# A change to a kernel

A Trainium2 kernel in Tile for eight cores. Each change is traced through the code before it is run; then its result is given, and at the end why.

## The kernel

This version passes the check below. Lines that stand in the diff are not repeated here, as marked.

~~~python
from concourse import mybir, masks
import concourse.bass as bass
F32 = mybir.dt.float32
BF = mybir.dt.bfloat16
I16 = mybir.dt.int16
U16 = mybir.dt.uint16
I8 = mybir.dt.int8
ALU = mybir.AluOpType
AF = mybir.ActivationFunctionType
AX = mybir.AxisListType.X
AXY = mybir.AxisListType.XY
CORES = ("core_a", "core_b", "hbm")
GROUPS = [list(range(8))]
NEG = -1e30
def input_shard_spec():
    return {
        "x": (CORES, None, None, None),
        "txt": (CORES, None, None),
        "L0_attn_Wqkv": (CORES, None),
        "L0_attn_Wproj": (CORES, None),
        "L0_ffn_w_gate": (CORES, None),
        "L0_ffn_w_up": (CORES, None),
        "L0_ffn_w_down": (CORES, None),
    }
def kernel(tc, ins, outs):
    nc = tc.nc
    with tc.sbuf_pool(name="sb", bufs=1) as sb, tc.psum_pool(name="ps", bufs=1) as pp:
        _body(tc, nc, sb, pp, ins, outs[0])
def _body(tc, nc, sb, pp, ins, out):
    V, A, G, PE = nc.vector, nc.scalar, nc.gpsimd, nc.tensor
# ... lines 31 to 37 stand in the diff
            inc = cc.remote_dma_broadcast_einops(dst, src, remote_sem=recv, repeat=pat)
# ... lines 39 to 75 stand in the diff
    V.memset(meanb[:], 1.0 / 256.0)
    onesf = st("onesf", [4, 128])
# ... lines 78 to 104 stand in the diff
    V.memset(eps_p[:], 1e-5)
    def allmax(m, k, tag):
        pt = ps()
        PE.transpose(pt[0:k, 0:128], m, idf[:])
        loc = st(f"am_l{tag}", [k, 1])
        V.tensor_reduce(loc[:], pt[0:k, 0:128], axis=AX, op=ALU.max)
        rem = st(f"am_r{tag}", [k, 8, 1])
        gather(rem[:], loc[:], "R p f -> S p R f")
        pb = ps()
        if k == 1:
            PE.matmul(pb[:, 0:8], onesf[0:1, :], rem[:].rearrange("p r f -> p (r f)"), start=True, stop=True)
        else:
            rm = st(f"am_m{tag}", [k, k, 8])
            V.tensor_tensor(rm[:], rem[:].rearrange("p r f -> p f r").to_broadcast([k, k, 8]),
                            idf[0:k, 0:k].unsqueeze(2).to_broadcast([k, k, 8]), ALU.mult)
            PE.matmul(pb[:, 0:8 * k], onesf[0:k, :], rm[:].rearrange("p a r -> p (a r)"), start=True, stop=True)
        res = st(f"am_o{tag}", [128, k])
        V.tensor_reduce(res[:], pb[:, 0:8 * k].rearrange("p (a r) -> p a r", r=8), axis=AX, op=ALU.max)
        return res
    def scale_of(mx, k, qmax, floor, tag):
        s = st(f"sc_{tag}", [128, k])
        V.tensor_scalar(s[:], mx[:], 1.0 / qmax, floor, ALU.mult, ALU.max)
# ... lines 127 to 231 stand in the diff
    V.tensor_copy(cen[:, 0:2], dd[:])
    V.tensor_copy(cen[:, 2:4], b2)
    pm = ps()
    for ct in range(2):
        PE.matmul(pm[:, 0:2], meanf[:], cen[:].rearrange("p (a c) -> p c a", c=2)[:, ct], start=ct == 0, stop=ct == 1)
    mb2 = st("mb2", [128, 2])
    V.tensor_copy(mb2[:], pm[:, 0:2])
    dc = st("dc", [128, 2])
    V.tensor_scalar(dc[:], dd[:], mb2[:, 0:1], None, ALU.subtract)
    b2c = st("b2c", [128, 2])
    V.tensor_scalar(b2c[:], b2, mb2[:, 1:2], None, ALU.subtract)
    svec = st("svec", [128, 4, 2])
    V.tensor_scalar(svec[:, 0], g2, 1.0 / 256, None, ALU.mult)
    V.tensor_tensor(svec[:, 1], svec[:, 0], g2, ALU.mult)
    V.scalar_tensor_tensor(svec[:, 2], svec[:, 0], 2.0, b2c[:], ALU.mult, ALU.mult)
    V.tensor_tensor(svec[:, 3], b2c[:], b2c[:], ALU.mult)
    sv_b = st("sv_b", [128, 3, 2], BF)
    V.tensor_copy(sv_b[:], svec[:, 0:3])
    pk0 = ps()
# ... lines 251 to 469 stand in the diff
    V.tensor_reduce(m4[:], mm[:], axis=AX, op=ALU.max)
    mx4 = allmax(m4[:], 4, "g")
    s4, i4 = scale_of(mx4, 4, 32767.0, 1e-12, "g")
    hs = st("hs", [128, 1])
    V.tensor_scalar(hs[:], s4[:, 0:1], 0.5, None, ALU.mult)
    c1 = st("c1", [128, 1])
# ... lines 476 to 481 stand in the diff
    su = st("su", [128, 6, 272], U16)
# ... lines 483 to 488 stand in the diff
        A.mul(uq[:, t], UP[:, t], i4[:, 1:2])
# ... lines 490 to 506 stand in the diff
~~~

## The check

Each version is built for the chip and then run in the instruction-level simulator with its race detector on. The run must end, and the outputs must be finite and agree with the reference within bounds. A version can fail by a data race, a semaphore race, a deadlock, NaN or inf, wrong values, a read of memory that it has not written, or a refusal by the build. The simulator fills memory that was never written with NaN and refuses most reads of bytes that still belong to an earlier tile. Tile gives a tile its slot at its first write; tiles of one tag take their slots in the order in which the code first writes them, while other ready work may be reordered; a deadlock over slots is found when the kernel is built. The race detector takes semaphore waits and drains, with what follows from them, as order. Queue order serves between TensorE's matmuls and transposes, except in the row-tile case below; on another engine it does not order a compute instruction's write after an earlier compute instruction's read, whatever the distance. It also counts as data races, when nothing orders them, two engines on one PSUM bank and 32-partition quadrant, reads included; two matmuls from different row tiles of one tiling mode into one bank and quadrant; and two Pool instructions in which different Q7 cores both read or both write the same 16 partitions, the cores being counted from each operand's start partition. A wait on an engine's compute instruction covers its earlier compute instructions. Most reads of SBUF or PSUM bytes last written under another tensor's name are refused, padding included.

## Change 1, to the kernel above

~~~diff
--- before.py
+++ after.py
@@ -31,7 +31,9 @@
     def st(name, shape, dt=F32):
         return sb.tile(shape, dt, name=name)
     def ps(name="ps", dt=F32):
-        return pp.tile([128, 512 if dt == F32 else 1024], dt, name=name, tag="ps", bufs=8)
+        return pp.tile([128, 512 if dt == F32 else 1024], dt, name=name, tag="ps", bufs=5)
+    def psS(name="psS"):
+        return pp.tile([128, 512], F32, name=name, tag="psS", bufs=3)
     def gather(dst, src, pat):
         with tc.collective(replica_groups=GROUPS, shared_outs=[dst], sems=1) as cc:
             (recv,) = cc.sems
@@ -39,37 +41,52 @@
             cc.wait_inc(recv, inc, acquire=[dst])
     x = ins["x"]
     X32 = st("X32", [32, 72, 96], BF)
+    X32v = X32[:].rearrange("(p s) n w -> s p n w", s=2)
     xv = x.rearrange("b c (h p) w -> p (b c h) w", p=16)
-    nc.sync.dma_start(out=X32[0:16], in_=xv)
-    nc.sync.dma_start(out=X32[16:32, :, 0:88], in_=xv[:, :, 8:96])
     W = st("W", [96, 8, 256], BF)
-    Wv = ins["L0_tok_W_mlp"].rearrange("(p s j c) d -> c s p j d", p=16, s=2, j=8)
-    for c in range(3):
-        for s in range(2):
-            nc.scalar.dma_start(out=W[32 * c + 16 * s:32 * c + 16 * s + 16], in_=Wv[c, s])
+    Wv = ins["L0_tok_W_mlp"].rearrange("(q j c) d -> c q j d", q=32, j=8)
+    nc.sync.dma_start(out=X32v[0], in_=xv)
+    nc.sync.dma_start(out=W[0:32], in_=Wv[0])
+    nc.sync.dma_start(out=X32v[1][:, :, 0:88], in_=xv[:, :, 8:96])
+    nc.sync.dma_start(out=W[32:64], in_=Wv[1])
+    nc.sync.dma_start(out=W[64:96], in_=Wv[2])
     wa = st("wa", [96, 256], BF)
-    G.dma_start(out=wa[:], in_=ins["L0_attn_Wqkv"][:, :])
+    nc.sync.dma_start(out=wa[:], in_=ins["L0_attn_Wqkv"][:, :])
     wp = st("wp", [32, 256], BF)
-    G.dma_start(out=wp[:], in_=ins["L0_attn_Wproj"][:, :])
+    nc.sync.dma_start(out=wp[:], in_=ins["L0_attn_Wproj"][:, :])
+    ones1 = st("ones1", [128, 1])
+    V.memset(ones1[:], 1.0)
+    seed = st("seed", [128, 1])
+    def open_table(func, after):
+        A.activation(seed[0:after.shape[0]], after, func, bias=ones1[0:after.shape[0]], scale=0.0)
+    open_table(AF.Abs_reciprocal_sqrt, ones1[:])
+    idf = st("idf", [128, 128])
+    masks.make_identity(nc, idf[:])
+    gb = st("gb", [32, 2, 24], BF)
+    G.dma_start(out=gb[:, 0], in_=ins["L0_tok_g1"].rearrange("(q f) -> q f", q=32))
+    G.dma_start(out=gb[:, 1], in_=ins["L0_tok_b1"].rearrange("(q f) -> q f", q=32))
+    vec = st("vec", [14, 128], BF)
     txt = st("txt", [128, 256], BF)
     G.dma_start(out=txt[:], in_=ins["txt"].rearrange("b t d -> (b t) d"))
-    gb = st("gb", [16, 2, 48], BF)
-    G.dma_start(out=gb[:, 0], in_=ins["L0_tok_g1"].rearrange("(p f) -> p f", p=16))
-    G.dma_start(out=gb[:, 1], in_=ins["L0_tok_b1"].rearrange("(p f) -> p f", p=16))
-    vec = st("vec", [14, 128], BF)
     for r0, n, key in ((0, 2, "L0_tok_b_mlp"), (2, 2, "L0_tok_g2"), (4, 2, "L0_tok_b2"),
                        (6, 6, "L0_attn_bqkv"), (12, 2, "L0_attn_bproj")):
         G.dma_start(out=vec[r0:r0 + n], in_=ins[key].rearrange("(r f) -> r f", f=128))
+    bvr = st("bvr", [1, 256], BF)
+    G.dma_start(out=bvr[:], in_=ins["L0_attn_bqkv"].rearrange("(r f) -> r f", f=256)[2:3])
+    mq = st("mq", [68, 4, 68], BF)
+    G.memset(mq[:], 0.0)
+    G.affine_select(out=mq[:], in_=mq[:], pattern=[[0, 4], [-1, 68]], compare_op=ALU.is_ge,
+                    fill=NEG, base=0, channel_multiplier=1)
     wl = st("wl", [96, 3, 256], BF)
     G.dma_start(out=wl[:, 0], in_=ins["L0_ffn_w_gate"][:, :])
     G.dma_start(out=wl[:, 1], in_=ins["L0_ffn_w_up"][:, :])
     wdv = ins["L0_ffn_w_down"].rearrange("r (j c) -> j r c", j=3)
     for j in range(3):
         G.dma_start(out=wl[32 * j:32 * j + 32, 2], in_=wdv[j])
-    idf = st("idf", [128, 128])
-    masks.make_identity(nc, idf[:])
     idb = st("idb", [128, 128], BF)
     V.tensor_copy(idb[:], idf[:])
+    Xd = st("Xd", [96, 145, 8], BF)
+    V.memset(Xd[:, 144], 1.0)
     onesb = st("onesb", [128, 128], BF)
     V.memset(onesb[:], 1.0)
     meanb = st("meanb", [128, 128], BF)
@@ -78,27 +95,9 @@
     V.memset(onesf[:], 1.0)
     meanf = st("meanf", [128, 128])
     V.memset(meanf[:], 1.0 / 256.0)
-    par = st("par", [128, 2])
-    V.tensor_reduce(par[:], idf[:].rearrange("p (g a d) -> p a g d", g=4, a=2), axis=AXY, op=ALU.max)
-    ones2 = st("ones2", [68, 2, 32], BF)
-    V.memset(ones2[:], 0.0)
-    V.memset(ones2[:, 0, 0:16], 1.0)
-    V.memset(ones2[:, 1, 16:32], 1.0)
-    mq = st("mq", [68, 4, 68], BF)
-    G.memset(mq[:], 0.0)
-    G.affine_select(out=mq[:], in_=mq[:], pattern=[[0, 4], [-1, 68]], compare_op=ALU.is_ge,
-                    fill=NEG, base=0, channel_multiplier=1)
-    mt = st("mt", [112, 68], BF)
-    V.memset(mt[:], 0.0)
-    G.affine_select(out=mt[0:68], in_=mt[0:68], pattern=[[1, 68]], compare_op=ALU.is_ge,
-                    fill=NEG, base=0, channel_multiplier=-1)
-    MT = [st(f"MT{b}", [112, 68], BF) for b in range(4)]
-    for b in range(4):
-        V.tensor_copy(MT[b][:], mt[:])
-    EI = st("EI", [112, 16, 68], BF)
-    V.memset(EI[:], 0.0)
-    V.tensor_copy(EI[0:68], idb[0:68, 0:68].unsqueeze(1).to_broadcast([68, 16, 68]))
-    V.tensor_copy(EI[96:112], idb[0:16, 0:16].unsqueeze(2).to_broadcast([16, 16, 68]))
+    Z = st("Z", [32, 160], BF)
+    V.memset(Z[:], 0.0)
+    V.tensor_copy(Z[:, 64:96], idb[0:32, 0:32])
     eps_n = st("eps_n", [128, 1])
     V.memset(eps_n[:], -1e-5)
     eps_p = st("eps_p", [128, 1])
@@ -127,105 +126,74 @@
         i = st(f"si_{tag}", [128, k])
         V.reciprocal(i[:], s[:])
         return s, i
-    wm = st("wm", [128, 2])
-    V.memset(wm[:], 0.0)
-    V.tensor_reduce(wm[0:96, 0:1], wa[:], axis=AX, op=ALU.max, apply_absolute_value=True)
-    V.tensor_reduce(wm[0:32, 1:2], wp[:], axis=AX, op=ALU.max, apply_absolute_value=True)
-    wmx = allmax(wm[:], 2, "w")
-    sw, iw = scale_of(wmx, 2, 127.0, 1e-8, "w")
-    wa8 = st("wa8", [96, 256], I8)
-    V.tensor_scalar(wa8[:], wa[:], iw[0:96, 0:1], None, ALU.mult)
-    waq = st("waq", [96, 256], BF)
-    V.tensor_copy(waq[:], wa8[:])
-    wp8 = st("wp8", [32, 256], I8)
-    V.tensor_scalar(wp8[:], wp[:], iw[0:32, 1:2], None, ALU.mult)
-    wpq = st("wpq", [32, 256], BF)
-    V.tensor_copy(wpq[:], wp8[:])
-    lm = st("lm", [96, 24])
-    V.tensor_reduce(lm[:], wl[:].rearrange("p a (n f) -> p (a n) f", f=32), axis=AX, op=ALU.max,
-                    apply_absolute_value=True)
-    ls = st("ls", [96, 24])
-    V.tensor_scalar(ls[:], lm[:], 1.0 / 7.0, 1e-12, ALU.mult, ALU.max)
-    li = st("li", [96, 24])
-    V.reciprocal(li[:], ls[:])
-    wl8 = st("wl8", [96, 24, 32], I8)
-    V.tensor_tensor(wl8[:], wl[:].rearrange("p a (n f) -> p (a n) f", f=32),
-                    li[:].unsqueeze(2).to_broadcast([96, 24, 32]), ALU.mult)
-    wlq = st("wlq", [96, 3, 256], BF)
-    V.tensor_tensor(wlq[:].rearrange("p a (n f) -> p (a n) f", f=32), wl8[:],
-                    ls[:].unsqueeze(2).to_broadcast([96, 24, 32]), ALU.mult)
-    pa = ps(dt=BF)
-    for k in range(2):
-        PE.transpose(pa[:, 96 * k:96 * k + 96], waq[:, 128 * k:128 * k + 128], idb[0:96, 0:96])
-    pay_a = st("pay_a", [128, 2, 96], BF)
-    V.tensor_copy(pay_a[:].rearrange("p a f -> p (a f)"), pa[:, 0:192])
-    WA = st("WA", [128, 2, 8, 96], BF)
-    gather(WA[:], pay_a[:], "R p a f -> S p a R f")
-    pb_ = ps(dt=BF)
-    for k in range(2):
-        PE.transpose(pb_[:, 32 * k:32 * k + 32], wpq[:, 128 * k:128 * k + 128], idb[0:32, 0:32])
-    pay_p = st("pay_p", [128, 2, 32], BF)
-    V.tensor_copy(pay_p[:].rearrange("p a f -> p (a f)"), pb_[:, 0:64])
-    WP = st("WP", [128, 2, 8, 32], BF)
-    gather(WP[:], pay_p[:], "R p a f -> S p a R f")
-    pay_l = st("pay_l", [128, 3, 2, 96], BF)
-    for a in range(3):
-        pl = ps(dt=BF)
-        for k in range(2):
-            PE.transpose(pl[:, 96 * k:96 * k + 96], wlq[:, a, 128 * k:128 * k + 128], idb[0:96, 0:96])
-        V.tensor_copy(pay_l[:, a].rearrange("p a f -> p (a f)"), pl[:, 0:192])
-    WG = st("WG", [128, 4, 8, 96], BF)
-    gather(WG[:], pay_l[:, 0:2].rearrange("p a k f -> p (a k) f"), "R p a f -> S p a R f")
-    WD = st("WD", [128, 6, 8, 32], BF)
-    gather(WD[:], pay_l[:, 2].rearrange("p k (j f) -> p (k j) f", j=3), "R p a f -> S p a R f")
-    WAf = WA[:].rearrange("p a r f -> p a (r f)")
-    WPf = WP[:].rearrange("p a r f -> p a (r f)")
-    WGf = WG[:].rearrange("p a r f -> p a (r f)")
-    WDf = WD[:].rearrange("p a r f -> p a (r f)")
+    def rsqrt(name, src, eps, shape):
+        r = st(name, shape)
+        A.activation(r[:], src, AF.Abs_reciprocal_sqrt, bias=eps)
+        return r
+    Xs = X32[:].rearrange("p (b c h) w -> p c b h w", b=4, c=3)
+    Xdv = Xd[:, 0:144].rearrange("p (b h w) f -> p b h w f", b=4, h=6)
+    for c in range(3):
+        for b in range(4):
+            src = Xs[:, c, b].rearrange("p h (w f) -> p h w f", f=16)[:, :, :, 0:8]
+            if c == 2:
+                A.copy(Xdv[64:96, b], src)
+            else:
+                V.tensor_copy(Xdv[32 * c:32 * c + 32, b], src)
+    Xp = Xd[:, 0:144]
+    XS = st("XS", [96, 144, 8], BF)
+    V.tensor_tensor(XS[:, 0:72], Xp[:, 0:72], Xp[:, 0:72], ALU.mult)
+    A.activation(XS[:, 72:144], Xp[:, 72:144], AF.Square)
+    psx, psq = psS(), psS()
+    for j in range(8):
+        PE.matmul(psx[:, 0:144], onesb[0:96, :], Xp[:, :, j], start=j == 0, stop=j == 7)
+    for j in range(8):
+        PE.matmul(psq[:, 0:144], onesb[0:96, :], XS[:, :, j], start=j == 0, stop=j == 7)
+    pg = ps()
+    for c in range(3):
+        PE.matmul(pg[0:96, 0:16], Z[:, 64 - 32 * c:160 - 32 * c],
+                  gb[:].rearrange("q a (j c) -> c q a j", c=3)[c], start=c == 0, stop=c == 2)
+    gbc = st("gbc", [96, 2, 8])
+    V.tensor_copy(gbc[:].rearrange("p a j -> p (a j)"), pg[0:96, 0:16])
+    b1c = st("b1c", [96, 8], BF)
+    V.tensor_copy(b1c[:], gbc[:, 1])
+    rm = st("rmean", [96, 8])
+    junk = st("junk", [96, 256], BF)
+    V.tensor_reduce(rm[:, 0:4], W[:, 0:4], axis=AX, op=ALU.add)
+    for j in range(4, 8):
+        A.activation(junk[:], W[:, j], AF.Copy, accum_out=rm[:, j:j + 1])
+    nr = st("nr", [96, 8])
+    V.scalar_tensor_tensor(nr[:, 4:8], rm[:, 4:8], -1.0 / 256, gbc[:, 0, 4:8], ALU.mult, ALU.mult)
+    V.tensor_scalar(rm[:, 0:4], rm[:, 0:4], 1.0 / 256.0, None, ALU.mult)
+    V.scalar_tensor_tensor(nr[:, 0:4], rm[:, 0:4], -1.0, gbc[:, 0, 0:4], ALU.mult, ALU.mult)
+    gW = st("gW", [96, 8, 256], BF)
+    for j in (0, 7, 1, 6, 2, 5, 3, 4):
+        if j < 5:
+            V.tensor_scalar(gW[:, j], W[:, j], gbc[:, 0, j:j + 1], nr[:, j:j + 1], ALU.mult, ALU.add)
+        else:
+            A.activation(gW[:, j], W[:, j], AF.Identity, scale=gbc[:, 0, j:j + 1], bias=nr[:, j:j + 1])
     pv = ps(dt=BF)
     PE.transpose(pv[:, 0:14], vec[:], idb[0:14, 0:14])
     cv = st("cv", [128, 14])
     V.tensor_copy(cv[:], pv[:, 0:14])
     bmlp, g2, b2 = cv[:, 0:2], cv[:, 2:4], cv[:, 4:6]
-    bq, bk, bv, bpr = cv[:, 6:8], cv[:, 8:10], cv[:, 10:12], cv[:, 12:14]
-    Z = st("Z", [16, 192], BF)
-    V.memset(Z[:], 0.0)
-    V.tensor_copy(Z[:, 96:112], idb[0:16, 0:16])
-    pg = ps()
-    for n, (c, s) in enumerate([(c, s) for c in range(3) for s in range(2)]):
-        off = 32 * c + 16 * s
-        PE.matmul(pg[0:96, 0:16], Z[:, 96 - off:192 - off],
-                  gb[:].rearrange("p a (s j c) -> c s p a j", s=2, j=8)[c, s],
-                  start=n == 0, stop=n == 5)
-    gbc = st("gbc", [96, 2, 8])
-    V.tensor_copy(gbc[:].rearrange("p a j -> p (a j)"), pg[0:96, 0:16])
-    b1c = st("b1c", [96, 8], BF)
-    V.tensor_copy(b1c[:], gbc[:, 1])
-    rm = st("rmean", [96, 8])
-    V.tensor_reduce(rm[:], W[:], axis=AX, op=ALU.add)
-    V.tensor_scalar(rm[:], rm[:], 1.0 / 256.0, None, ALU.mult)
-    gW = st("gW", [96, 8, 256], BF)
-    for j in range(8):
-        V.tensor_scalar(gW[:, j], W[:, j], rm[:, j:j + 1], gbc[:, 0, j:j + 1], ALU.subtract, ALU.mult)
-    Xd = st("Xd", [96, 4, 6, 96], BF)
-    Xs = X32[:].rearrange("p (b c h) w -> p c b h w", b=4, c=3)
-    for c in range(3):
-        V.tensor_copy(Xd[32 * c:32 * c + 32, :, :, 0:88], Xs[:, c, :, :, 0:88])
-    Xp = Xd[:].rearrange("p b h w -> p (b h) w").rearrange("p t (w f) -> p t w f", f=16)[:, :, :, 0:8]
-    XS = st("XS", [96, 24, 6, 8], BF)
-    A.activation(XS[:], Xp, AF.Square)
-    pc = ps()
-    for ct in range(2):
-        for j in range(8):
-            PE.matmul(pc[:, ct:ct + 1], gW[:, j, 128 * ct:128 * ct + 128], onesb[0:96, 0:1],
-                      start=j == 0, stop=j == 7)
+    bq, bk, bpr = cv[:, 6:8], cv[:, 8:10], cv[:, 12:14]
     pd = ps()
     for ct in range(2):
         for j in range(8):
             PE.matmul(pd[:, ct:ct + 1], W[:, j, 128 * ct:128 * ct + 128], b1c[:, j:j + 1],
                       start=j == 0, stop=j == 7)
-    cc_ = st("cc_", [128, 2])
-    V.tensor_copy(cc_[:], pc[:, 0:2])
+    pP = [psS(), ps()]
+    for ct in range(2):
+        for n, j in enumerate((0, 7, 1, 6, 2, 5, 3, 4)):
+            PE.matmul(pP[ct][:, 0:145], gW[:, j, 128 * ct:128 * ct + 128], Xd[:, :, j],
+                      start=n == 0, stop=n == 7)
+    mu = st("mu", [128, 144])
+    A.mul(mu[:], psx[:, 0:144], 1.0 / 768)
+    mu2 = st("mu2", [128, 144])
+    A.activation(mu2[:], psx[:, 0:144], AF.Square, scale=1.0 / 768)
+    var1 = st("var1", [128, 144])
+    V.scalar_tensor_tensor(var1[:], psq[:, 0:144], 1.0 / 768, mu2[:], ALU.mult, ALU.subtract)
+    r1 = rsqrt("r1", var1[:], eps_n[:], [128, 144])
     dd = st("dd", [128, 2])
     V.tensor_tensor(dd[:], pd[:, 0:2], bmlp, ALU.add)
     cen = st("cen", [128, 4])
@@ -251,219 +219,306 @@
     for ct in range(2):
         PE.matmul(pk0[:, 0:1], meanf[:], svec[:, 3, ct:ct + 1], start=ct == 0, stop=ct == 1)
     k0 = st("k0", [128, 1])
-    V.tensor_copy(k0[:], pk0[:, 0:1])
-    psx, psq = ps(), ps()
-    for j in range(8):
-        PE.matmul(psx[:, 0:144], onesb[0:96, :], Xp[:, :, :, j], start=j == 0, stop=j == 7)
-    for j in range(8):
-        PE.matmul(psq[:, 0:144], onesb[0:96, :], XS[:, :, :, j], start=j == 0, stop=j == 7)
-    pP = [ps(), ps()]
-    for ct in range(2):
-        for j in range(8):
-            PE.matmul(pP[ct][:, 0:144], gW[:, j, 128 * ct:128 * ct + 128], Xp[:, :, :, j],
-                      start=j == 0, stop=j == 7)
-    mu = st("mu", [128, 144])
-    A.mul(mu[:], psx[:, 0:144], 1.0 / 768)
-    mu2 = st("mu2", [128, 144])
-    V.tensor_tensor(mu2[:], mu[:], mu[:], ALU.mult)
-    var1 = st("var1", [128, 144])
-    V.scalar_tensor_tensor(var1[:], psq[:, 0:144], 1.0 / 768, mu2[:], ALU.mult, ALU.subtract)
-    def rsqrt(name, src, eps, shape):
-        t = st(name + "_l", shape)
-        A.activation(t[:], src, AF.Ln, bias=eps[:])
-        r = st(name, shape)
-        A.activation(r[:], t[:], AF.Exp, scale=-0.5)
-        return r
-    r1 = rsqrt("r1", var1[:], eps_n, [128, 144])
-    yb = st("yb", [128, 2, 144], BF)
-    ys = st("ys", [128, 2, 144], BF)
-    for ct in range(2):
-        t = st(f"yt{ct}", [128, 144])
-        V.scalar_tensor_tensor(t[:], mu[:], cc_[:, ct:ct + 1], pP[ct][:, 0:144], ALU.mult, ALU.subtract)
-        V.scalar_tensor_tensor(t[:], t[:], -1.0, r1[:], ALU.mult, ALU.mult)
-        V.tensor_scalar(yb[:, ct], t[:], dc[:, ct:ct + 1], None, ALU.add)
-        A.activation(ys[:, ct], t[:], AF.Square, bias=dc[:, ct:ct + 1])
-    pS = [ps(), ps(), ps(), ps()]
-    for ct in range(2):
-        PE.matmul(pS[1][:, 0:144], sv_b[:, 0, ct:ct + 1].to_broadcast([128, 128]), yb[:, ct], start=ct == 0, stop=ct == 1)
-    for ct in range(2):
-        PE.matmul(pS[3][:, 0:144], sv_b[:, 2, ct:ct + 1].to_broadcast([128, 128]), yb[:, ct], start=ct == 0, stop=ct == 1)
-    for ct in range(2):
-        PE.matmul(pS[0][:, 0:144], meanb[:], ys[:, ct], start=ct == 0, stop=ct == 1)
-    for ct in range(2):
-        PE.matmul(pS[2][:, 0:144], sv_b[:, 1, ct:ct + 1].to_broadcast([128, 128]), ys[:, ct], start=ct == 0, stop=ct == 1)
-    r2 = rsqrt("r2", pS[0][:, 0:144], eps_n, [128, 144])
-    e1 = st("e1", [128, 144])
-    V.tensor_tensor(e1[:], pS[2][:, 0:144], r2[:], ALU.mult)
-    V.tensor_tensor(e1[:], pS[3][:, 0:144], e1[:], ALU.add)
-    V.tensor_tensor(e1[:], e1[:], r2[:], ALU.mult)
-    mz = st("mz", [128, 144])
-    V.tensor_tensor(mz[:], pS[1][:, 0:144], r2[:], ALU.mult)
-    mz2 = st("mz2", [128, 144])
-    V.tensor_tensor(mz2[:], mz[:], mz[:], ALU.mult)
-    v3 = st("v3", [128, 144])
-    V.scalar_tensor_tensor(v3[:], e1[:], k0[:, 0:1], mz2[:], ALU.add, ALU.subtract)
-    r3 = rsqrt("r3", v3[:], eps_p, [128, 144])
+    V.tensor_scalar(k0[:], pk0[:, 0:1], 1e-5, None, ALU.add)
     H = st("H", [128, 2, 4, 68])
     U = st("U", [128, 2, 4, 68])
-    zt = st("zt", [128, 2, 144])
-    V.tensor_tensor(zt[:], yb[:], r2[:].unsqueeze(1).to_broadcast([128, 2, 144]), ALU.mult)
-    for ct in range(2):
-        V.tensor_scalar(zt[:, ct], zt[:, ct], g2[:, ct:ct + 1], b2c[:, ct:ct + 1], ALU.mult, ALU.add)
-        V.tensor_scalar(H[:, ct, :, 0:36], zt[:, ct].rearrange("p (b t) -> p b t", b=4), mb2[:, 1:2],
-                        bpr[:, ct:ct + 1], ALU.add, ALU.add)
-    uz = st("uz", [128, 2, 144])
-    V.tensor_tensor(uz[:], zt[:], mz[:].unsqueeze(1).to_broadcast([128, 2, 144]), ALU.subtract)
-    for ct in range(2):
-        V.tensor_tensor(U[:, ct, :, 0:36], uz[:, ct].rearrange("p (b t) -> p b t", b=4),
-                        r3[:].rearrange("p (b t) -> p b t", b=4), ALU.mult)
     stt = st("stt", [128, 6])
     V.bn_stats(stt[:], txt[:])
     mv = st("mv", [128, 2])
     V.bn_aggr(mv[:], stt[:])
-    rt = rsqrt("rt", mv[:, 1:2], eps_p, [128, 1])
+    rt = rsqrt("rt", mv[:, 1:2], eps_p[:], [128, 1])
     ut = st("ut", [128, 256])
     V.tensor_scalar(ut[:], txt[:], mv[:, 0:1], rt[:, 0:1], ALU.subtract, ALU.mult)
+    um = st("um", [128, 3])
+    V.tensor_reduce(um[:, 2:3], ut[:], axis=AX, op=ALU.max, apply_absolute_value=True)
     for ct in range(2):
         p1 = ps()
         PE.transpose(p1[:, 0:128], ut[:, 128 * ct:128 * ct + 128], idf[:])
-        V.tensor_copy(U[:, ct, :, 36:68], p1[:, 0:128].rearrange("p (b t) -> p b t", b=4))
+        A.copy(U[:, ct, :, 36:68], p1[:, 0:128].rearrange("p (b t) -> p b t", b=4))
         p2 = ps(dt=BF)
         PE.transpose(p2[:, 0:128], txt[:, 128 * ct:128 * ct + 128], idb[:])
-        V.tensor_scalar(H[:, ct, :, 36:68], p2[:, 0:128].rearrange("p (b t) -> p b t", b=4), bpr[:, ct:ct + 1],
-                        None, ALU.add)
-    Uf = U[:].rearrange("p c b t -> p (c b t)")
-    Hf = H[:].rearrange("p c b t -> p c (b t)")
-    def quant8(src, tag):
-        m = st(f"qm{tag}", [128, 1])
-        V.tensor_reduce(m[:], src, axis=AX, op=ALU.max, apply_absolute_value=True)
-        mx = allmax(m[:], 1, tag)
+        A.activation(H[:, ct, :, 36:68], p2[:, 0:128].rearrange("p (b t) -> p b t", b=4), AF.Identity,
+                     bias=bpr[:, ct:ct + 1])
+    yb = st("yb", [128, 2, 144], BF)
+    ys = st("ys", [128, 2, 144], BF)
+    for ct in range(2):
+        t = st(f"yt{ct}", [128, 144])
+        ccs = st(f"ccs{ct}", [128, 1])
+        V.tensor_copy(ccs[:], pP[ct][:, 144:145])
+        V.scalar_tensor_tensor(t[:], mu[:], ccs[:, 0:1], pP[ct][:, 0:144], ALU.mult, ALU.subtract)
+        V.scalar_tensor_tensor(t[:], t[:], -1.0, r1[:], ALU.mult, ALU.mult)
+        V.tensor_scalar(yb[:, ct], t[:], dc[:, ct:ct + 1], None, ALU.add)
+        A.activation(ys[:, ct], t[:], AF.Square, bias=dc[:, ct:ct + 1])
+    pS = [ps(), ps(), psS(), psS()]
+    for ct in range(2):
+        PE.matmul(pS[1][:, 0:144], sv_b[:, 0, ct:ct + 1].to_broadcast([128, 128]), yb[:, ct], start=ct == 0, stop=ct == 1)
+    for ct in range(2):
+        PE.matmul(pS[0][:, 0:144], meanb[:], ys[:, ct], start=ct == 0, stop=ct == 1)
+    for ct in range(2):
+        PE.matmul(pS[2][:, 0:144], sv_b[:, 1, ct:ct + 1].to_broadcast([128, 128]), ys[:, ct], start=ct == 0, stop=ct == 1)
+    for ct in range(2):
+        PE.matmul(pS[3][:, 0:144], sv_b[:, 2, ct:ct + 1].to_broadcast([128, 128]), yb[:, ct], start=ct == 0, stop=ct == 1)
+    r2 = rsqrt("r2", pS[0][:, 0:144], eps_n[:], [128, 144])
+    q1 = st("q1", [128, 144])
+    A.activation(q1[:], pS[1][:, 0:144], AF.Square)
+    e1 = st("e1", [128, 144])
+    V.tensor_tensor(e1[:], pS[2][:, 0:144], q1[:], ALU.subtract)
+    V.tensor_tensor(e1[:], e1[:], r2[:], ALU.mult)
+    V.tensor_tensor(e1[:], pS[3][:, 0:144], e1[:], ALU.add)
+    V.tensor_tensor(e1[:], e1[:], r2[:], ALU.mult)
+    r3 = rsqrt("r3", e1[:], k0[:], [128, 144])
+    mz = st("mz", [128, 144])
+    V.tensor_tensor(mz[:], pS[1][:, 0:144], r2[:], ALU.mult)
+    zt = st("zt", [128, 2, 144])
+    V.tensor_tensor(zt[:], yb[:], r2[:].unsqueeze(1).to_broadcast([128, 2, 144]), ALU.mult)
+    uz = st("uz", [128, 2, 144])
+    for ct in range(2):
+        V.tensor_scalar(zt[:, ct], zt[:, ct], g2[:, ct:ct + 1], b2c[:, ct:ct + 1], ALU.mult, ALU.add)
+    V.tensor_tensor(uz[:], zt[:], mz[:].unsqueeze(1).to_broadcast([128, 2, 144]), ALU.subtract)
+    for ct in range(2):
+        V.tensor_tensor(U[:, ct, :, 0:36], uz[:, ct].rearrange("p (b t) -> p b t", b=4),
+                        r3[:].rearrange("p (b t) -> p b t", b=4), ALU.mult)
+        V.tensor_reduce(um[:, ct:ct + 1], U[:, ct, :, 0:36], axis=AXY, op=ALU.max, apply_absolute_value=True)
+    open_table(AF.Exp, r3[:, 0:1])
+    wm = st("wm", [128, 2])
+    V.memset(wm[:], 0.0)
+    V.tensor_reduce(wm[0:96, 0:1], wa[:], axis=AX, op=ALU.max, apply_absolute_value=True)
+    V.tensor_reduce(wm[0:32, 1:2], wp[:], axis=AX, op=ALU.max, apply_absolute_value=True)
+    wmx = allmax(wm[:], 2, "w")
+    sw, iw = scale_of(wmx, 2, 127.0, 1e-8, "w")
+    wa8 = st("wa8", [96, 256], I8)
+    V.tensor_scalar(wa8[:], wa[:], iw[0:96, 0:1], None, ALU.mult)
+    waq = st("waq", [96, 256], BF)
+    V.tensor_copy(waq[:], wa8[:])
+    wp8 = st("wp8", [32, 256], I8)
+    V.tensor_scalar(wp8[:], wp[:], iw[0:32, 1:2], None, ALU.mult)
+    wpq = st("wpq", [32, 256], BF)
+    V.tensor_copy(wpq[:], wp8[:])
+    pa = ps(dt=BF)
+    for k in range(2):
+        PE.transpose(pa[:, 128 * k:128 * k + 96], waq[:, 128 * k:128 * k + 128], idb[0:96, 0:96])
+        PE.transpose(pa[:, 128 * k + 96:128 * k + 128], wpq[:, 128 * k:128 * k + 128], idb[0:32, 0:32])
+    pay_a = st("pay_a", [128, 2, 128], BF)
+    V.tensor_copy(pay_a[:].rearrange("p a f -> p (a f)"), pa[:, 0:256])
+    WA = st("WA", [128, 2, 8, 128], BF)
+    gather(WA[:], pay_a[:], "R p a f -> S p a R f")
+    def quant8(src, m, tag):
+        mx = allmax(m, 1, tag)
         s, i = scale_of(mx, 1, 127.0, 1e-8, tag)
-        q8 = st(f"q8{tag}", [128, 544], I8)
+        q8 = st(f"q8{tag}", [128, 2, 272], I8)
         qb = st(f"qb{tag}", [128, 2, 272], BF)
         for ct in range(2):
-            V.tensor_scalar(q8[:, 272 * ct:272 * ct + 272], src[:, 272 * ct:272 * ct + 272], i[:, 0:1], None, ALU.mult)
-            A.copy(qb[:, ct], q8[:, 272 * ct:272 * ct + 272])
+            V.tensor_scalar(q8[:, ct], src[:, ct], i[:, 0:1], None, ALU.mult)
+            A.copy(qb[:, ct], q8[:, ct])
         return s, qb
-    s1, XQ = quant8(Uf, "x")
+    umx = st("umx", [128, 1])
+    V.tensor_reduce(umx[:], um[:], axis=AX, op=ALU.max)
+    s1, XQ = quant8(U[:].rearrange("p c b t -> p c (b t)"), umx[:], "x")
+    for ct in range(2):
+        V.tensor_scalar(H[:, ct, :, 0:36], zt[:, ct].rearrange("p (b t) -> p b t", b=4), mb2[:, 1:2],
+                        bpr[:, ct:ct + 1], ALU.add, ALU.add)
+    Hf = H[:].rearrange("p c b t -> p c (b t)")
+    lm = st("lm", [96, 24])
+    V.tensor_reduce(lm[:], wl[:].rearrange("p a (n f) -> p (a n) f", f=32), axis=AX, op=ALU.max,
+                    apply_absolute_value=True)
+    ls = st("ls", [96, 24])
+    V.tensor_scalar(ls[:], lm[:], 1.0 / 7.0, 1e-12, ALU.mult, ALU.max)
+    li = st("li", [96, 24])
+    V.reciprocal(li[:], ls[:])
+    wl8 = st("wl8", [96, 24, 32], I8)
+    wlq = st("wlq", [96, 3, 256], BF)
+    for a in range(3):
+        V.tensor_tensor(wl8[:, 8 * a:8 * a + 8], wl[:, a].rearrange("p (n f) -> p n f", f=32),
+                        li[:, 8 * a:8 * a + 8].unsqueeze(2).to_broadcast([96, 8, 32]), ALU.mult)
+        V.tensor_tensor(wlq[:, a].rearrange("p (n f) -> p n f", f=32), wl8[:, 8 * a:8 * a + 8],
+                        ls[:, 8 * a:8 * a + 8].unsqueeze(2).to_broadcast([96, 8, 32]), ALU.mult)
+    pay_l = st("pay_l", [128, 3, 2, 96], BF)
+    for a in range(3):
+        pl = ps(dt=BF)
+        for k in range(2):
+            PE.transpose(pl[:, 96 * k:96 * k + 96], wlq[:, a, 128 * k:128 * k + 128], idb[0:96, 0:96])
+        A.copy(pay_l[:, a].rearrange("p a f -> p (a f)"), pl[:, 0:192])
+    WG = st("WG", [128, 4, 8, 96], BF)
+    gather(WG[:], pay_l[:, 0:2].rearrange("p a k f -> p (a k) f"), "R p a f -> S p a R f")
+    WD = st("WD", [128, 6, 8, 32], BF)
+    gather(WD[:], pay_l[:, 2].rearrange("p k (j f) -> p (k j) f", j=3), "R p a f -> S p a R f")
+    WGf = WG[:].rearrange("p a r f -> p a (r f)")
+    WDf = WD[:].rearrange("p a r f -> p a (r f)")
+    par = st("par", [128, 2])
+    V.tensor_reduce(par[:], idf[:].rearrange("p (g a d) -> p a g d", g=4, a=2), axis=AXY, op=ALU.max)
+    spare = st("spare", [128, 2])
+    for a in range(2):
+        V.tensor_reduce(spare[:, a:a + 1], idf[:].rearrange("p (g r) -> p r g", g=4)[:, 16 * (1 - a)], axis=AX, op=ALU.max)
+    bqp = st("bqp", [128, 2, 2])
+    bkp = st("bkp", [128, 2, 2])
+    for ct in range(2):
+        V.tensor_scalar(bqp[:, ct], par[:], bq[:, ct:ct + 1], None, ALU.mult)
+        V.scalar_tensor_tensor(bkp[:, ct], par[:], bk[:, ct:ct + 1], spare[:], ALU.mult, ALU.add)
+    pbv = ps()
+    PE.matmul(pbv[0:68, 0:256], onesb[0:1, 0:68], bvr[:], start=True, stop=True)
+    bvb = st("bvb", [68, 256])
+    A.copy(bvb[:], pbv[0:68, 0:256])
+    WAx = WA[:, :, :, 0:96]
+    WAf = st("WAf", [128, 2, 768], BF)
+    WPf = st("WPf", [128, 2, 256], BF)
+    for k in range(2):
+        V.tensor_copy(WAf[:, k].rearrange("p (r f) -> p r f", r=8), WA[:, k, :, 0:96])
+        V.tensor_copy(WPf[:, k].rearrange("p (r f) -> p r f", r=8), WA[:, k, :, 96:128])
+    wms = st("wms", [128, 2])
+    V.tensor_reduce(wms[:], WPf[:], axis=AX, op=ALU.add)
+    wmn = st("wmn", [128, 2], BF)
+    V.tensor_scalar(wmn[:], wms[:], -1.0 / 256, None, ALU.mult)
+    V17 = st("V17", [68, 4, 16, 17], BF)
+    G.memset(V17[:], 1.0)
+    mxz = [st(f"mxz{b}", [68, 2, 256], BF) for b in range(4)]
+    for b in range(4):
+        G.memset(mxz[b][:], 0.0)
+    om = st("om", [128, 4])
+    V.memset(om[:], 0.0)
     sq = st("sq", [128, 1])
     V.tensor_tensor(sq[:], s1[:], sw[:, 0:1], ALU.mult)
     skp = st("skp", [128, 2])
     V.tensor_scalar(skp[:], par[:], sq[:, 0:1], None, ALU.mult)
-    bkp = st("bkp", [128, 2, 2])
-    for ct in range(2):
-        V.tensor_scalar(bkp[:, ct], par[:], bk[:, ct:ct + 1], None, ALU.mult)
-    QT = st("QT", [128, 2, 272], BF)
-    K2 = st("K2", [128, 2, 2, 272], BF)
+    Q2 = st("Q2", [128, 4, 4, 68], BF)
+    QM = st("QM", [128, 4, 4, 68], BF)
+    K2 = st("K2", [128, 4, 272], BF)
     for ct in range(2):
         pk = ps()
         for k in range(2):
             PE.matmul(pk[:, 0:272], WAf[:, k, 256 + 128 * ct:384 + 128 * ct], XQ[:, k], start=k == 0, stop=k == 1)
         for a in range(2):
-            V.tensor_scalar(K2[:, ct, a], pk[:, 0:272], skp[:, a:a + 1], bkp[:, ct, a:a + 1], ALU.mult, ALU.add)
+            V.tensor_scalar(K2[:, 2 * ct + a], pk[:, 0:272], skp[:, a:a + 1], bkp[:, ct, a:a + 1], ALU.mult, ALU.add)
         pq = ps()
         for k in range(2):
             PE.matmul(pq[:, 0:272], WAf[:, k, 128 * ct:128 * ct + 128], XQ[:, k], start=k == 0, stop=k == 1)
-        A.activation(QT[:, ct], pq[:, 0:272], AF.Identity, bias=bq[:, ct:ct + 1], scale=sq[:, 0:1])
-    V2 = st("V2", [68, 4, 8, 2, 32], BF)
-    G.memset(V2[:], 0.0)
-    for b in range(4):
+        for a in range(2):
+            A.activation(Q2[:, :, 2 * ct + a], pq[:, 0:272].rearrange("p (b t) -> p b t", b=4), AF.Identity,
+                         bias=bqp[:, ct, a:a + 1], scale=skp[:, a:a + 1])
+    OT = st("OT", [128, 2, 4, 68])
+    def values(b):
         pvv = ps()
         for k in range(2):
             PE.matmul(pvv[0:68, 0:256], XQ[:, k, 68 * b:68 * b + 68], WAf[:, k, 512:768], start=k == 0, stop=k == 1)
-        pvr = pvv[0:68, 0:256].rearrange("p (h a d) -> p h a d", h=8, a=2)
-        A.copy(V2[:, b, :, 0, 0:16], pvr[:, :, 0])
-        A.copy(V2[:, b, :, 1, 16:32], pvr[:, :, 1])
-    O = st("O", [128, 2, 4, 68])
-    for b in range(4):
+        V.scalar_tensor_tensor(V17[:, b, :, 0:16], pvv[0:68, 0:256].rearrange("p (h d) -> p h d", d=16), sq[0:68, 0:1],
+                               bvb[:].rearrange("p (h d) -> p h d", d=16), ALU.mult, ALU.add)
+    def scores(b):
         tb = slice(68 * b, 68 * b + 68)
-        mx = st(f"mx{b}", [68, 16], BF)
         for g in range(4):
-            s_ = ps()
+            s_ = psS()
             PE.matmul(s_[0:68, 0:272], idb[0:68, 0:68], mq[:].rearrange("p a k -> p (a k)"), start=True, stop=False)
-            for ct in range(2):
-                PE.matmul(s_[0:68, 136 * ct:136 * ct + 136], QT[32 * g:32 * g + 32, ct, tb],
-                          K2[32 * g:32 * g + 32, ct, :, tb], start=False, stop=ct == 1,
-                          tile_position=(32 * g, 0))
-            V.tensor_reduce(mx[:, 4 * g:4 * g + 4], s_[0:68, 0:272].rearrange("p (a k) -> p a k", k=68),
-                            axis=AX, op=ALU.max, negate=True)
-        pt = ps(dt=BF)
-        PE.transpose(pt[0:16, 0:68], mx[:], idb[0:68, 0:68])
-        V.tensor_copy(MT[b][96:112], pt[0:16, 0:68])
+            for n in range(4):
+                PE.matmul(s_[0:68, 68 * n:68 * n + 68], Q2[32 * g:32 * g + 32, b, n],
+                          K2[32 * g:32 * g + 32, n, tb], start=False, stop=n == 3, tile_position=(32 * g, 0))
+            V.tensor_reduce(mxz[b][:, :, 16:240].rearrange("p c (a x) -> p c a x", a=2)[:, :, :, 32 * g],
+                            s_[0:68, 0:272].rearrange("p (c a k) -> p c a k", c=2, a=2), axis=AX, op=ALU.max, negate=True)
+    def probs(b):
+        tb = slice(68 * b, 68 * b + 68)
+        pt = ps()
+        for ct in range(2):
+            for a in range(2):
+                PE.matmul(pt[:, 68 * (2 * ct + a):68 * (2 * ct + a) + 68],
+                          mxz[b][:, ct, 128 * a:128 * a + 128], idb[0:68, 0:68], start=True, stop=True)
+        V.tensor_tensor(QM[:, b].rearrange("p a t -> p (a t)"), pt[:, 0:272], Q2[:, b].rearrange("p a t -> p (a t)"), ALU.add)
         P = st(f"P{b}", [68, 16, 68], BF)
         for g in range(4):
             t_ = ps()
-            for i in range(4):
-                PE.matmul(t_[0:68, 68 * i:68 * i + 68], EI[:, 4 * g + i], MT[b][:], start=True, stop=False)
-                PE.matmul(t_[0:68, 68 * i:68 * i + 68], K2[32 * g:32 * g + 32, i // 2, i % 2, tb],
-                          QT[32 * g:32 * g + 32, i // 2, tb], start=False, stop=True, tile_position=(32 * g, 0))
+            for n in range(4):
+                PE.matmul(t_[0:68, 68 * n:68 * n + 68], K2[32 * g:32 * g + 32, n, tb],
+                          QM[32 * g:32 * g + 32, b, n], start=True, stop=True, tile_position=(32 * g, 0))
             A.activation(P[:, 4 * g:4 * g + 4].rearrange("p a k -> p (a k)"), t_[0:68, 0:272], AF.Exp, scale=0.25)
-        num, den = ps(), ps()
+            if g % 2:
+                hc = slice(4 * g - 4, 4 * g + 4)
+                G.affine_select(out=P[:, hc], in_=P[:, hc], pattern=[[0, 8], [1, 68]], compare_op=ALU.is_ge,
+                                fill=0.0, base=0, channel_multiplier=-1)
+        return P
+    def mix(b, P):
+        o_ = ps()
+        for h in range(16):
+            PE.matmul(o_[0:68, 17 * h:17 * h + 17], P[:, 4 * ((h // 2) % 4) + 2 * (h // 8) + h % 2], V17[:, b, h], start=True, stop=True)
+        ov = o_[0:68, 0:272].rearrange("p (h d) -> p h d", d=17)
+        rec = st(f"rec{b}", [68, 16])
+        V.reciprocal(rec[:], ov[:, :, 16])
+        Ot = st(f"Ot{b}", [68, 256])
+        V.tensor_tensor(Ot[:].rearrange("p (h d) -> p h d", d=16), ov[:, :, 0:16],
+                        rec[:].unsqueeze(2).to_broadcast([68, 16, 16]), ALU.mult)
+        pt = ps()
         for ct in range(2):
-            for g in range(4):
-                for a in range(2):
-                    PE.matmul(num[32 * g:32 * g + 32, 68 * ct:68 * ct + 68], V2[:, b, 4 * ct + g, a],
-                              P[:, 4 * g + 2 * ct + a], start=a == 0, stop=a == 1, tile_position=(0, 32 * g))
-                    PE.matmul(den[32 * g:32 * g + 32, 68 * ct:68 * ct + 68], ones2[:, a],
-                              P[:, 4 * g + 2 * ct + a], start=a == 0, stop=a == 1, tile_position=(0, 32 * g))
-        rd = st(f"rd{b}", [128, 136])
-        A.activation(rd[:], den[:, 0:136], AF.Ln)
-        A.activation(rd[:], rd[:], AF.Exp, scale=-1.0)
-        V.scalar_tensor_tensor(O[:, :, b], num[:, 0:136].rearrange("p (c t) -> p c t", c=2), sq[:, 0:1],
-                               rd[:].rearrange("p (c t) -> p c t", c=2), ALU.mult, ALU.mult)
-    Of = O[:].rearrange("p c b t -> p c (b t)")
-    for ct in range(2):
-        V.tensor_scalar(Of[:, ct], Of[:, ct], bv[:, ct:ct + 1], None, ALU.add)
-    s2, OQ = quant8(O[:].rearrange("p c b t -> p (c b t)"), "o")
+            PE.transpose(pt[:, 68 * ct:68 * ct + 68], Ot[:, 128 * ct:128 * ct + 128], idf[0:68, 0:68])
+        V.tensor_reduce(om[0:68, b:b + 1], Ot[:], axis=AX, op=ALU.max, apply_absolute_value=True)
+        A.copy(OT[:, :, b], pt[:, 0:136].rearrange("p (c t) -> p c t", c=2))
+    scores(0)
+    for b in range(4):
+        values(b)
+        if b < 3:
+            scores(b + 1)
+        P = probs(b)
+        if b == 3:
+            open_table(AF.Abs_reciprocal_sqrt, P[:, 15, 0:1])
+        mix(b, P)
+    omx = st("omx", [128, 1])
+    V.tensor_reduce(omx[:], om[:], axis=AX, op=ALU.max)
+    s2, OQ = quant8(OT[:].rearrange("p c b t -> p c (b t)"), omx[:], "o")
+    Hb = st("Hb", [128, 2, 272], BF)
+    G.tensor_copy(Hb[:], Hf)
+    pmH = ps()
+    for ct in range(2):
+        PE.matmul(pmH[:, 0:272], meanb[:], Hb[:, ct], start=ct == 0, stop=ct == 1)
+    Hc = st("Hc", [128, 2, 272])
+    for ct in range(2):
+        V.tensor_tensor(Hc[:, ct], Hf[:, ct], pmH[:, 0:272], ALU.subtract)
     sp = st("sp", [128, 1])
     V.tensor_tensor(sp[:], s2[:], sw[:, 1:2], ALU.mult)
-    H2 = st("H2", [128, 2, 272])
-    H2b = st("H2b", [128, 2, 272], BF)
-    for ct in range(2):
-        pj = ps()
-        for k in range(2):
-            PE.matmul(pj[:, 0:272], WPf[:, k, 128 * ct:128 * ct + 128], OQ[:, k], start=k == 0, stop=k == 1)
-        V.scalar_tensor_tensor(H2[:, ct], pj[:, 0:272], sp[:, 0:1], Hf[:, ct], ALU.mult, ALU.add)
-        A.copy(H2b[:, ct], H2[:, ct])
-    pmn = ps()
-    for ct in range(2):
-        PE.matmul(pmn[:, 0:272], meanb[:], H2b[:, ct], start=ct == 0, stop=ct == 1)
     HC = st("HC", [128, 2, 272])
     HS = st("HS", [128, 2, 272], BF)
-    for ct in range(2):
-        V.tensor_tensor(HC[:, ct], H2[:, ct], pmn[:, 0:272], ALU.subtract)
+    pvr_ = ps()
+    for ct in range(2):
+        pj = ps()
+        for k in range(2):
+            PE.matmul(pj[:, 0:272], WPf[:, k, 128 * ct:128 * ct + 128], OQ[:, k], start=k == 0, stop=False)
+        for k in range(2):
+            PE.matmul(pj[:, 0:272], wmn[:, k:k + 1].to_broadcast([128, 128]), OQ[:, k], start=False, stop=k == 1)
+        V.scalar_tensor_tensor(HC[:, ct], pj[:, 0:272], sp[:, 0:1], Hc[:, ct], ALU.mult, ALU.add)
         A.activation(HS[:, ct], HC[:, ct], AF.Square)
-    pvr_ = ps()
-    for ct in range(2):
         PE.matmul(pvr_[:, 0:272], meanb[:], HS[:, ct], start=ct == 0, stop=ct == 1)
-    r4 = rsqrt("r4", pvr_[:, 0:272], eps_p, [128, 272])
+    r4 = rsqrt("r4", pvr_[:, 0:272], eps_p[:], [128, 272])
     U2 = st("U2", [128, 2, 272])
-    V.tensor_tensor(U2[:], HC[:], r4[:].unsqueeze(1).to_broadcast([128, 2, 272]), ALU.mult)
-    m3 = st("m3", [128, 1])
-    V.tensor_reduce(m3[:], U2[:].rearrange("p c t -> p (c t)"), axis=AX, op=ALU.max, apply_absolute_value=True)
-    mx3 = allmax(m3[:], 1, "f")
+    m3 = st("m3", [128, 3])
+    G.tensor_tensor(U2[:, 1], HC[:, 1], r4[:], ALU.mult)
+    V.tensor_tensor(U2[:, 0], HC[:, 0], r4[:], ALU.mult)
+    for ct in range(2):
+        V.tensor_reduce(m3[:, ct:ct + 1], U2[:, ct], axis=AX, op=ALU.max, apply_absolute_value=True)
+    V.tensor_tensor(m3[:, 2:3], m3[:, 0:1], m3[:, 1:2], ALU.max)
+    open_table(AF.Silu, r4[:, 0:1])
+    mx3 = allmax(m3[:, 2:3], 1, "f")
     s3, i3 = scale_of(mx3, 1, 32767.0, 1e-12, "f")
     x16 = st("x16", [128, 2, 272], I16)
     XF = st("XF", [128, 2, 272], BF)
     for ct in range(2):
         V.tensor_scalar(x16[:, ct], U2[:, ct], i3[:, 0:1], None, ALU.mult)
         V.tensor_copy(XF[:, ct], x16[:, ct])
+    H2b = st("H2b", [128, 2, 272], BF)
+    for ct in range(2):
+        pj = ps()
+        for k in range(2):
+            PE.matmul(pj[:, 0:272], WPf[:, k, 128 * ct:128 * ct + 128], OQ[:, k], start=k == 0, stop=k == 1)
+        V.scalar_tensor_tensor(H2b[:, ct], pj[:, 0:272], sp[:, 0:1], Hf[:, ct], ALU.mult, ALU.add)
     GT = st("GT", [128, 6, 272])
     UP = st("UP", [128, 6, 272])
     SI = st("SI", [128, 6, 272])
     OO = st("OO", [128, 6, 272])
     mm = st("mm", [128, 4, 6])
     for t in range(6):
-        p1 = ps()
+        p1 = psS()
         for k in range(2):
             PE.matmul(p1[:, 0:272], WGf[:, k, 128 * t:128 * t + 128], XF[:, k], start=k == 0, stop=k == 1)
-        A.activation(GT[:, t], p1[:, 0:272], AF.Identity, scale=s3[:, 0:1])
         A.activation(SI[:, t], p1[:, 0:272], AF.Silu, scale=s3[:, 0:1])
         p2 = ps()
         for k in range(2):
             PE.matmul(p2[:, 0:272], WGf[:, 2 + k, 128 * t:128 * t + 128], XF[:, k], start=k == 0, stop=k == 1)
         A.activation(UP[:, t], p2[:, 0:272], AF.Identity, scale=s3[:, 0:1])
+        A.activation(GT[:, t], p1[:, 0:272], AF.Identity, scale=s3[:, 0:1])
         G.tensor_tensor(OO[:, t], SI[:, t], UP[:, t], ALU.mult)
+    for t in range(6):
         for n, src in enumerate((GT, UP, SI, OO)):
             V.tensor_reduce(mm[:, n, t:t + 1], src[:, t], axis=AX, op=ALU.max, apply_absolute_value=True)
     m4 = st("m4", [128, 4])
@@ -476,6 +531,7 @@
     V.scalar_tensor_tensor(c1[:], s4[:, 0:1], 1.0 / 65536, i4[:, 2:3], ALU.mult, ALU.mult)
     c2 = st("c2", [128, 1])
     V.scalar_tensor_tensor(c2[:], s4[:, 1:2], s4[:, 2:3], i4[:, 3:4], ALU.mult, ALU.mult)
+    H2s = st("H2s", [128, 2, 272], BF)
     gq = st("gq", [128, 6, 272], I16)
     uq = st("uq", [128, 6, 272], I16)
     th = st("th", [128, 6, 272])
@@ -483,6 +539,7 @@
     pq_ = st("pq_", [128, 6, 272], I16)
     oq = st("oq", [128, 6, 272], I16)
     OB = st("OB", [128, 6, 272], BF)
+    po = [ps() for b in range(4)]
     for t in range(6):
         A.mul(gq[:, t], GT[:, t], i4[:, 0:1])
         A.activation(th[:, t], gq[:, t], AF.Tanh, scale=hs[:, 0:1])
@@ -490,17 +547,19 @@
         V.tensor_scalar(su[:, t], th[:, t], 32768.0, 32768.0, ALU.mult, ALU.add)
         V.scalar_tensor_tensor(pq_[:, t], gq[:, t], c1[:, 0:1], su[:, t], ALU.mult, ALU.mult)
         V.scalar_tensor_tensor(oq[:, t], pq_[:, t], c2[:, 0:1], uq[:, t], ALU.mult, ALU.mult)
-        V.tensor_scalar(OB[:, t], oq[:, t], s4[:, 3:4], None, ALU.mult)
-    OUT = st("OUT", [68, 4, 256], BF)
-    for b in range(4):
-        tb = slice(68 * b, 68 * b + 68)
-        po = ps()
-        for t in range(6):
-            PE.matmul(po[0:68, 0:256], OB[:, t, tb], WDf[:, (t % 2) * 3 + t // 2], start=t == 0, stop=t == 5, skip_group_check=True)
+        G.tensor_copy(OB[:, t], oq[:, t])
+        if t == 0:
+            V.tensor_scalar(H2s[:], H2b[:], i4[:, 3:4], None, ALU.mult)
+        for b in range(4):
+            tb = slice(68 * b, 68 * b + 68)
+            PE.matmul(po[b][0:68, 0:256], OB[:, t, tb], WDf[:, (t % 2) * 3 + t // 2], start=t == 0, stop=t == 5, skip_group_check=True)
             if t == 0:
                 for ct in range(2):
-                    PE.matmul(po[0:68, 128 * ct:128 * ct + 128], H2b[:, ct, tb], idb[:], start=False, stop=False, skip_group_check=True)
-        A.copy(OUT[:, b], po[0:68, 0:256])
-    ALLO = st("ALLO", [68, 8, 4, 256], BF)
-    gather(ALLO[:].rearrange("p r b d -> p r (b d)"), OUT[:].rearrange("p b d -> p (b d)"), "R p f -> S p R f")
-    nc.sync.dma_start(out=out.rearrange("n t d -> t n d"), in_=ALLO[:].rearrange("t r b d -> t (r b) d"))
+                    PE.matmul(po[b][0:68, 128 * ct:128 * ct + 128], H2s[:, ct, tb], idb[:], start=False, stop=False, skip_group_check=True)
+    OUT = st("OUT", [68, 4, 256], BF)
+    ovw = out.rearrange("(r b) t d -> b t r d", b=4)
+    for b in range(4):
+        A.mul(OUT[:, b], po[b][0:68, 0:256], s4[0:68, 3:4])
+        ALL = st(f"ALL{b}", [68, 8, 256], BF)
+        gather(ALL[:], OUT[:, b], "R p f -> S p R f")
+        nc.sync.dma_start(out=ovw[b], in_=ALL[:])
~~~

### Trace

1. Hunks, in order.
 - `ps` goes from 8 to 5 buffers, and `psS` is added with 3 (8 banks in all).
 - The X32/W layout is interleaved, and loads move to sync. `open_table`, `bvr`, `Xd[96,145,8]` and `Z[32,160]` are new. ones2, MT and EI go.
 - `rsqrt` becomes one activation. gW is split over V and A. Column 144 supplies the sum formerly in `cc_`.
 - The algebra of r3 changes, and U's maximum is taken in pieces.
 - The weight gathers for Wqkv and Wproj merge into WA.
 - Attention uses Q2, QM, K2 with a spare row, mxz, V17 and OT.
 - The projection mean moves to `wmn`. H2b is computed later.
 - OB becomes unscaled, with H2s, four `po` banks and four output gathers.

2. Input layout. `X32v = ..."(p s) n w -> s p n w"` puts image row p, shift 8s on partition 2p+s. Each DMA steps partitions in its leading dim only, which is the form the Trainium skill's DMA rules allow. Wv has row q*24+j*3+c with q=2p+s, equal to the old p*48+s*24+j*3+c. W[32c+q] therefore matches X32[q]. Are unwritten X32 bytes read? Odd partitions lack columns 88..95. `src` takes w groups 0..5, offsets 0..7, so the last column is 87. No.

3. Xd: for each c,b the source is [32,6,6,8] and Xdv[32c:32c+32,b] is the same. All 144 rows are written for c=0..2, row 144 by the memset to 1. XS rows 0:72 come from V and 72:144 from A. Nothing is missing before psx, psq and pP.

4. gbc: the slice of Z is 64-32c to 160-32c, width 96. Its identity sits at 64-(64-32c)=32c: 0, 32, 64. The last slice is 0:96 and the first 64:160, inside Z. gb[q] holds 24 values as (j c), matching W. Z's identity comes from idb, written above it.

5. gW: new W*g + nr, nr = -sum/256*g. For j 0..3 rm is scaled by 1/256 first and then multiplied by -1; for 4..7 the unscaled rm is used with -1/256. The scaling touches only 0:4. All eight j are written. The matmul order 0,7,1,6,2,5,3,4 has start on n=0 and stop on n=7. Column 144 gives the sum of gW over rows and j, the old `cc_`. `ccs` copies it to SBUF, and the next V operation has one PSUM tensor input.

6. Slots. psS: psx, psq, pP[0] fill three. pS[2] and pS[3] need two of those slots; the readers of psx and psq, mu, mu2 and var1, precede and need no later slot. ps: pg, pv, pd, pP[1], pm fill five; pk0 needs one of those slots, and pg's is freed by the gbc copy. The text p1/p2 tiles are drained by A. pP[1] waits only on mu and `ccs`. Could pS wait on itself? pS[1], pS[0] in ps and pS[2], pS[3] in psS total two each, with every earlier tile having a reader ahead. No cycle.

7. r3. Old: S2*r2² + S3*r2 + k0 - (S1*r2)² + 1e-5. New: ((S2-S1²)*r2 + S3)*r2 with bias k0, into which 1e-5 is added. Equal. The first V operation reads pS[2] and SBUF q1; A and V both read pS[1], an overlap that Tile's same-bank tracking orders. All rsqrt callers now pass an AP.

8. `open_table` reads `after` with scale 0 and bias 1, so 0*x+1 is finite if x is finite. The operands ones1, r3, P[:,15,0:1] ([68,1], with seed[0:68]) and r4 are all written first.

9. WA payload: pa columns 128k..+96 and +96..128, for k=0,1, cover 256. K=96 and K=32 transposes share a bank: do they come from different row tiles of one mode? Both start at row 0 and the sizes 128 and 32 are different modes, so queue order serves. The transposes never accumulate. WAf and WPf unpack 96 and 32 per rank, giving 768 and 256.

10. Spare rows. par[p,a]=1 where (p%32)//16=a. spare[p,a]=1 where p%32=16(1-a). K2[:,2ct+a] thus has head values in half a and a single 1 in the other half. Q2 uses skp and bqp, zero in that other half. In `scores` the spare row contributes 0*1. Correct.

11. mxz index: 16+112a+32g. For a=0,g=0: 16; a=0,g=3: 112; a=1,g=0: 128; a=1,g=3: 224. Slicing at 128a gives rows 16+32g and 32g, which are 32g+16(1-a). pt then places -max on the spare row, and QM=pt+Q2 makes K2·QM = score - max. The other entries come from G.memset, so they are zero. All four g write before `probs(b)` reads; scores(b+1) touches a different mxz.

12. Banks in `scores`/`probs`. Each s_ takes one K=68 mask matmul with start, then four from row tile 32g only. Each t_ takes row tile 32g only. Does slot reuse mix row tiles? The next g in the same slot waits for the V reduce or A Exp of the former, which itself waited for its matmuls. Closed by those readers.

13. Mask. P has key on partitions and query on free; `q - p >= 0` keeps. Two select calls cover heads 0..7 and 8..15 (g=1,3). Non-causal exponentials precede the fill; overflow needs a difference above about 350, implausible for normalised inputs at width 16, and the fill replaces them.

14. `mix`: head h=8ct+2g+a reads P index 4g+2ct+a. h=0→0, h=7→13 (g=3,ct=0,a=1), h=15→15. V17 column 16 is 1, so ov[:,:,16] is the denominator, positive through the diagonal. 17*16=272 columns fit a bank. Repeated starts clear bits, not data, and no output accumulates later. bvb is added before weighting by normalised P, equivalent to the old bv. om rows 68..127 are memset.

15. Projection: Hc = H - mean(Hb), with Hb from Pool in SBUF. pj adds OQ·(-row mean) on every partition. So HC is the old centred H2 up to bf16 rounding of the mean. pvr_ stays open across the second pj, but in another bank, so its bits survive. H's image and text parts are both written before Hb.

16. Pool: memset, select, copy and multiply all start at partition 0 with SBUF operands, so a Q7 core keeps its own 16 partitions. PSUM is never a Pool operand.

17. FFN end: SI, UP and GT are written before the reductions. OB=oq, H2s=H2b/s4, and A.mul restores s4. H2s is written at t=0 before its reads. Four po tiles of five ps slots stay open in separate banks; start is at t=0 and stop at t=5 for each. No other ps tile is needed meanwhile.

18. Output: four gathers, each with its own ALL{b} [68,8,256]. ovw "(r b) t d -> b t r d" matches rank r, batch b as before. The collective's `acquire=[dst]` stands and its use is unchanged.

19. Space: EI, MT, ALLO and others go, and Q2, QM, mxz and ALL0..3 come. ALL0..3 together equal ALLO's 16 KiB. Growth is small.

20. No fault found. The riskiest new access is the strided mxz write and the spare-row read, closed by the equality 16+112a+32g = 128a+32g+16(1-a). Residual risk lies in builder support for `Abs_reciprocal_sqrt` and `accum_out`, and in bf16 tolerance. The forecast is a pass.

Verdict before the run: it passes the check (chance of passing: 80 in 100).

### Result

The version passed the check.

## Why change 1 passed

A near version failed with a data race:

~~~text
concourse.bass_interp.WorkerRaceCondition: Worker process crashed during simulation: 1 (exit code 1), 2 (exit code 1), 4 (exit code 1), 5 (exit code 1), 6 (exit code 1), 7 (exit code 1), 8 (exit code 1)
[cut]
~~~

From that version to this one:

~~~diff
--- before.py
+++ after.py
@@ -404,14 +404,12 @@
     def scores(b):
         tb = slice(68 * b, 68 * b + 68)
-        for ct in range(2):
-            for gh in range(2):
-                s_ = psS()
-                PE.matmul(s_[0:68, 0:272], idb[0:68, 0:68], mq[:].rearrange("p a k -> p (a k)"), start=True, stop=False)
-                for n in range(4):
-                    g, a = 2 * gh + n // 2, n % 2
-                    PE.matmul(s_[0:68, 68 * n:68 * n + 68], Q2[32 * g:32 * g + 32, b, 2 * ct + a],
-                              K2[32 * g:32 * g + 32, 2 * ct + a, tb], start=False, stop=n == 3, tile_position=(32 * g, 0))
-                V.tensor_reduce(mxz[b][:, ct, 16:240].rearrange("p (a x) -> p a x", a=2)[:, :, 64 * gh:64 * gh + 33:32].rearrange("p a g -> p g a"),
-                                s_[0:68, 0:272].rearrange("p (g a k) -> p g a k", g=2, a=2), axis=AX, op=ALU.max, negate=True)
+        for g in range(4):
+            s_ = psS()
+            PE.matmul(s_[0:68, 0:272], idb[0:68, 0:68], mq[:].rearrange("p a k -> p (a k)"), start=True, stop=False)
+            for n in range(4):
+                PE.matmul(s_[0:68, 68 * n:68 * n + 68], Q2[32 * g:32 * g + 32, b, n],
+                          K2[32 * g:32 * g + 32, n, tb], start=False, stop=n == 3, tile_position=(32 * g, 0))
+            V.tensor_reduce(mxz[b][:, :, 16:240].rearrange("p c (a x) -> p c a x", a=2)[:, :, :, 32 * g],
+                            s_[0:68, 0:272].rearrange("p (c a k) -> p c a k", c=2, a=2), axis=AX, op=ALU.max, negate=True)
     def probs(b):
         tb = slice(68 * b, 68 * b + 68)
@@ -423,21 +421,19 @@
         V.tensor_tensor(QM[:, b].rearrange("p a t -> p (a t)"), pt[:, 0:272], Q2[:, b].rearrange("p a t -> p (a t)"), ALU.add)
         P = st(f"P{b}", [68, 16, 68], BF)
-        for ct in range(2):
-            for gh in range(2):
-                t_ = ps()
-                for n in range(4):
-                    g, a = 2 * gh + n // 2, n % 2
-                    PE.matmul(t_[0:68, 68 * n:68 * n + 68], K2[32 * g:32 * g + 32, 2 * ct + a, tb],
-                              QM[32 * g:32 * g + 32, b, 2 * ct + a], start=True, stop=True, tile_position=(32 * g, 0))
-                hs_ = slice(8 * ct + 4 * gh, 8 * ct + 4 * gh + 4)
-                A.activation(P[:, hs_].rearrange("p a k -> p (a k)"), t_[0:68, 0:272], AF.Exp, scale=0.25)
-            hc = slice(8 * ct, 8 * ct + 8)
-            G.affine_select(out=P[:, hc], in_=P[:, hc], pattern=[[0, 8], [1, 68]], compare_op=ALU.is_ge,
-                            fill=0.0, base=0, channel_multiplier=-1)
+        for g in range(4):
+            t_ = ps()
+            for n in range(4):
+                PE.matmul(t_[0:68, 68 * n:68 * n + 68], K2[32 * g:32 * g + 32, n, tb],
+                          QM[32 * g:32 * g + 32, b, n], start=True, stop=True, tile_position=(32 * g, 0))
+            A.activation(P[:, 4 * g:4 * g + 4].rearrange("p a k -> p (a k)"), t_[0:68, 0:272], AF.Exp, scale=0.25)
+            if g % 2:
+                hc = slice(4 * g - 4, 4 * g + 4)
+                G.affine_select(out=P[:, hc], in_=P[:, hc], pattern=[[0, 8], [1, 68]], compare_op=ALU.is_ge,
+                                fill=0.0, base=0, channel_multiplier=-1)
         return P
     def mix(b, P):
         o_ = ps()
         for h in range(16):
-            PE.matmul(o_[0:68, 17 * h:17 * h + 17], P[:, h], V17[:, b, h], start=True, stop=True)
+            PE.matmul(o_[0:68, 17 * h:17 * h + 17], P[:, 4 * ((h // 2) % 4) + 2 * (h // 8) + h % 2], V17[:, b, h], start=True, stop=True)
         ov = o_[0:68, 0:272].rearrange("p (h d) -> p h d", d=17)
         rec = st(f"rec{b}", [68, 16])
~~~

The place most easily broken is the PSUM tile that receives the K=32 matmuls of a head group. In the passing version `for g in range(4)` opens one `s_` or `t_` per g, and all four matmuls carry `tile_position=(32 * g, 0)`. One bank therefore meets one 32-row tile. The next user of the slot waits for the `V.tensor_reduce` or the `Exp` that read it, and those waited for the matmuls.

In the near version `g, a = 2 * gh + n // 2, n % 2` put n=0,1 on row tile 64*gh and n=2,3 on row tile 64*gh+32, both into output partitions 0 to 67 of one bank. The rule is the check's and the PSUM page's: two TensorE writes from different row tiles of one tiling mode into one bank and quadrant are not ordered by the queue, and different columns do not help. The printed message says only `WorkerRaceCondition` and names no pair, so the n=1 and n=2 matmuls are the likely pair, in `scores` or in `probs`. The regrouping kept the arithmetic, because `mix` reads P at `4 * ((h // 2) % 4) + 2 * (h // 8) + h % 2` and `mxz` is written at `32 * g` for both ct.

On a chip. No chip run of this version is shown, and a pass in the simulator leaves that open.

The trace in hindsight. The forecast was right. Step 12 decided it: `s_` and `t_` each take K=32 matmuls from one row tile, and a reader separates the uses of a slot. Steps 11 and 14 checked the regrouped indices; recomputed, 16+112a+32g = 128a+32g+16(1-a), and h=7 gives 13. Step 20, however, ranked the strided `mxz` write and the spare row as riskiest, not the row tile per bank.

Step 6 holds: the `ps` tiles are first written in the order pg, pv, pd, `pP[1]`, pm, pk0, so pk0 takes the slot that the gbc copy frees. The `allmax` tiles come only after the `pS` tiles. Step 13 has one false detail: the two selects cover P indices 0 to 7 and 8 to 15, not heads 0..7 and 8..15. By the index that step 14 uses, these are heads 0 to 3 with 8 to 11, and heads 4 to 7 with 12 to 15. Every head is still masked, so the forecast is not affected. The pass settles the doubts on `Abs_reciprocal_sqrt`, `accum_out` and bf16 tolerance.

To carry over. When matmuls with `tile_position=(32 * g, 0)` are regrouped into PSUM tiles, list the row tiles that write each bank and quadrant between two reads. More than one row tile of the same mode is a race when nothing orders them, even at disjoint columns.
